# A change to a kernel

A Trainium2 kernel in raw Bass. Each change is traced through the code before it is run; then its result is given, and at the end why.

## The inputs

The reference program's inputs, by name, type and shape:

~~~text
x: float32 [64, 128, 128]
ctx_1024: float32 [64, 77, 128]
fside_BxSxS2_0: float32 [64, 128, 77]
mask_BxSxS2_ff0: float32 [64, 128, 77]
L0_attn_w_qkv: float32 [384, 128]
L0_attn_w_swiglu: float32 [256, 128]
L0_attn_w_out: float32 [128, 128]
L0_xattn_Wq: float32 [128, 128]
L0_xattn_bq: float32 [128]
L0_xattn_Wk: float32 [128, 128]
L0_xattn_bk: float32 [128]
L0_xattn_Wv: float32 [128, 128]
L0_xattn_bv: float32 [128]
L0_xattn_Wo: float32 [128, 128]
L0_xattn_bo: float32 [128]
L0_ffn_router_w: float32 [8, 128]
L0_ffn_expert_bias: float32 [8]
L0_ffn_w1: float32 [8, 256, 128]
L0_ffn_w3: float32 [8, 256, 128]
L0_ffn_w2: float32 [8, 128, 256]
L0_ffn_sw1: float32 [2, 256, 128]
L0_ffn_sw3: float32 [2, 256, 128]
L0_ffn_sw2: float32 [2, 128, 256]
L1_attn_W_in: float32 [128, 512]
L1_attn_b_in: float32 [512]
L1_attn_conv_w: float32 [256, 1, 4]
L1_attn_conv_b: float32 [256]
L1_attn_x_proj_w: float32 [256, 48]
L1_attn_dt_proj_w: float32 [16, 256]
L1_attn_dt_bias: float32 [256]
L1_attn_A_log: float32 [256, 16]
L1_attn_D_param: float32 [256]
L1_attn_W_out: float32 [256, 128]
L1_attn_b_out: float32 [128]
L1_xattn_Wq: float32 [128, 1024]
L1_xattn_bq: float32 [1024]
L1_xattn_Wk: float32 [128, 1024]
L1_xattn_bk: float32 [1024]
L1_xattn_Wv: float32 [128, 1024]
L1_xattn_bv: float32 [1024]
L1_xattn_Wo: float32 [1024, 128]
L1_xattn_bo: float32 [128]
L1_xattn_ln_gamma: float32 [128]
L1_xattn_ln_beta: float32 [128]
L1_ffn_w_gate: float32 [512, 128]
L1_ffn_w_up: float32 [512, 128]
L1_ffn_w_down: float32 [128, 512]
~~~

## The kernel

This version passes the check below. Parts that the changes do not touch are left out, as marked.

~~~python
from contextlib import ExitStack
import numpy as np
import concourse.bass as bass
from concourse import mybir
F32 = mybir.dt.float32
BF16 = mybir.dt.bfloat16
U32 = mybir.dt.uint32
ALU = mybir.AluOpType
ACT = mybir.ActivationFunctionType
AX = mybir.AxisListType
ds = bass.ds
B, T, D = 64, 128, 128
S2 = 77
GB = 4
NG = B // GB
GT = GB * T
ROW = D + 2
REGION = B * T
ET = 256
# ... lines 20 to 29 left out
        self.sem = sem
        self.per_pass = per_pass
    def at(self, done, k):
        return done * self.per_pass + k
def behind(i, n):
    return not isinstance(i, int) or i >= n
def clear_spent(core, sp):
    for signal in core.spent:
        sp.sem_clear(signal.sem)
class Core:
    to_whole = 1.5 * 2.0 ** 23
    def __init__(self, nc, ctx, ins, out):
        self.nc, self.ctx, self.ins, self.out = nc, ctx, ins, out
        self.spent, self.spent_ctx = [], ExitStack()
        self.own, self.own_ctx = [], ExitStack()
    def sb(self, name, shape, dt=F32):
        return self.ctx.enter_context(self.nc.sbuf_tensor(name, shape, dt))
# ... lines 47 to 49 left out
        self.own, self.own_ctx = [], ExitStack()
    def lasting(self, name, per_pass):
        return Signal(self.ctx.enter_context(self.nc.semaphore(name)), per_pass)
    def sig(self, name, per_pass=1):
        self.own.append(Signal(self.own_ctx.enter_context(self.nc.semaphore(name)), per_pass))
        return self.own[-1]
def setup(core):
    nc = core.nc
    with nc.Block() as block:
# ... lines 59 to 70 left out
        def _(pool):
# ... lines 72 to 74 left out
            nc.gpsimd.memset(core.minus_half[:, :], -0.5)
            nc.gpsimd.memset(core.euler[:, :], float(np.e))
            nc.gpsimd.memset(core.ln_eps[:, :], LN_EPS)
# ... lines 78 to 90 stand in the diff
    mean_odd, spread_odd = core.stats[:, :, 4], core.stats[:, :, 5]
    nc.vector.tensor_tensor(gap[:, :], mean_even, mean_odd, ALU.subtract)
    nc.vector.tensor_tensor(core.rstd[:, :], spread_even, spread_odd, ALU.add).then_inc(folded, 1)
    nc.vector.tensor_tensor(core.mean[:, :], mean_even, mean_odd, ALU.add)
    dve.wait_ge(folded, 8 * done + 1)
    nc.vector.scalar_tensor_tensor(gap[:, :], gap[:, :], half_n / 2.0, gap[:, :],
                                   ALU.mult, ALU.mult).then_inc(folded, 1)
    dve.wait_ge(folded, 8 * done + 2)
    nc.vector.tensor_tensor(core.rstd[:, :], core.rstd[:, :], gap[:, :], ALU.add).then_inc(folded, 1)
    dve.wait_ge(folded, 8 * done + 3)
    nc.vector.tensor_scalar(core.rstd[:, :], core.rstd[:, :], 1.0 / D, LN_EPS,
                            ALU.mult, ALU.add).then_inc(folded, 1)
    nc.vector.tensor_scalar(core.mean[:, :], core.mean[:, :], 0.5, None, ALU.mult)
    dve.wait_ge(core.rooted, done + 1)
    nc.vector.reciprocal(root[:, :], root[:, :]).then_inc(folded, 1)
    dve.wait_ge(folded, 8 * done + 5)
    nc.vector.tensor_tensor(turn[:, :], core.rstd[:, :], root[:, :], ALU.mult).then_inc(folded, 1)
    dve.wait_ge(folded, 8 * done + 6)
    nc.vector.scalar_tensor_tensor(turn[:, :], turn[:, :], -0.5, root[:, :],
                                   ALU.mult, ALU.mult).then_inc(folded, 1)
    dve.wait_ge(folded, 8 * done + 7)
    nc.vector.scalar_tensor_tensor(core.rstd[:, :], turn[:, :], 1.5, root[:, :],
                                   ALU.add, ALU.mult).then_inc(folded, 1)
def phase_aft(core):
    nc = core.nc
    x = core.x
    with ExitStack() as ctx:
        def sb(name, shape, dt=F32):
            return ctx.enter_context(nc.sbuf_tensor(name, shape, dt))
        def ps(name, shape, dt=F32):
            return ctx.enter_context(nc.psum_tensor(name, shape, dt))
        core.next_signals()
        def sig(name, per_pass=1):
            return core.sig(name, per_pass)
# ... lines 125 to 153 left out
        x_normed = sig("a_x_normed")
        x_turned = sig("a_x_turned")
# ... lines 156 to 180 left out
        measured = sig("a_measured")
        def on(g):
            return 0 <= g < NG
# ... lines 184 to 186 left out
        block = ctx.enter_context(nc.Block())
# ... lines 188 to 478 left out
        def sb(name, shape, dt=F32):
            return ctx.enter_context(nc.sbuf_tensor(name, shape, dt))
        def ps(name, shape, dt=F32):
            return ctx.enter_context(nc.psum_tensor(name, shape, dt))
        core.next_signals()
        def sig(name, per_pass=1):
            return core.sig(name, per_pass)
        shift = sb("b_shift", [128, B])
# ... lines 487 to 510 left out
        x_normed = sig("b_x_normed")
        bo_added = sig("b_bo_added")
        x_turned = sig("b_x_turned")
        xT_ready = sig("b_xT_ready")
# ... lines 515 to 521 left out
        lowered = sig("b_lowered")
# ... lines 523 to 526 left out
        pT_ready = sig("b_pT_ready", per)
# ... lines 528 to 530 left out
        x_steps = sig("b_x_steps", 2)
        def on(i, k):
            return not isinstance(i, int) or 0 <= i + k < B
# ... lines 534 to 536 left out
        block = ctx.enter_context(nc.Block())
# ... lines 538 to 781 left out
        core.y_dram = nc.dram_tensor("m_y_scratch", [2 * B * T, D], F32, kind="Internal").ap()
        core.tabled = core.lasting("tabled", 1)
        core.rows_scattered = [core.lasting(f"m_scattered{n}", 128) for n in range(5)]
        core.y_scattered = [core.lasting(f"e_scattered{n}", 32) for n in range(8)]
# ... lines 786 to 793 left out
        def sb(name, shape, dt=F32):
            return ctx.enter_context(nc.sbuf_tensor(name, shape, dt))
        def ps(name, shape, dt=F32):
            return ctx.enter_context(nc.psum_tensor(name, shape, dt))
        core.next_signals()
        def sig(name, per_pass=1):
            return core.sig(name, per_pass)
        ones = sb("m_ones", [128, 128])
        which = sb("m_which", [128, top_k, GB * routed])
        shift = sb("m_shift", [128, B])
# ... lines 804 to 820 left out
        index = sb("m_index", [128, slots, top_k * GB], U32)
# ... lines 822 to 841 left out
        shifted = sig("m_shifted", 2)
        x_normed = sig("m_x_normed")
        x_doubled = sig("m_x_doubled")
        ids_set = sig("m_ids_set")
        x_turned = sig("m_x_turned")
        xT_ready = sig("m_xT_ready")
# ... lines 848 to 859 left out
        core.shared_left = left
# ... lines 861 to 1148 left out
def run_experts(core, table, y_dram, block):
# ... lines 1150 to 1152 left out
    with ExitStack() as ctx:
        def sb(name, shape, dt=F32):
            return ctx.enter_context(nc.sbuf_tensor(name, shape, dt))
        def ps(name, shape, dt=F32):
            return ctx.enter_context(nc.psum_tensor(name, shape, dt))
        core.next_signals()
        def sig(name, per_pass=1):
            return core.sig(name, per_pass)
# ... lines 1161 to 1166 left out
        index = sb("e_index", [128, y_slots, lots], U32)
# ... lines 1168 to 1173 left out
        x_turned = sig("e_x_turned")
        xT_ready = sig("e_xT_ready")
# ... lines 1176 to 1346 left out
def phase_scan(core, block):
# ... lines 1348 to 1364 left out
    with ExitStack() as ctx:
        def sb(name, shape, dt=F32):
            return ctx.enter_context(nc.sbuf_tensor(name, shape, dt))
        def ps(name, shape, dt=F32):
            return ctx.enter_context(nc.psum_tensor(name, shape, dt))
        core.next_signals()
        def sig(name, per_pass=1):
            return core.sig(name, per_pass)
        tap_w = core.w["s_taps"]
        shift = sb("s_shift", [128, B])
# ... lines 1375 to 1394 left out
        f_ps = ps("s_f_ps", [128, 2, GT])
# ... lines 1396 to 1401 left out
        measured = sig("s_measured")
# ... lines 1403 to 1418 left out
        cleared = sig("s_cleared", 2)
        x_normed = sig("s_x_normed")
        bo_added = sig("s_bo_added")
        x_turned = sig("s_x_turned")
        xT_ready = sig("s_xT_ready")
# ... lines 1424 to 1445 left out
        summed = sig("s_summed", len(inline))
        y_ready = sig("s_y_ready")
        o_ready = sig("s_o_ready")
        x_steps = sig("s_x_steps")
# ... lines 1450 to 1455 left out
        lots = -(-B * S2 // 128)
        parts = 16 * 128 // 512
        lot_slots, stages = 3, 3
        lotT = sb("s_lotT", [128, lot_slots, 128])
# ... lines 1460 to 1466 stand in the diff
            if g < NG - 2:
# ... lines 1468 to 1994 left out
        def _(pe):
# ... lines 1996 to 2189 left out
            project_res(1, 1, 0)
# ... lines 2191 to 2197 stand in the diff
    per = heads // banks
# ... lines 2199 to 2201 left out
    begin, ahead_x, ahead_turn, ahead_k, ahead_v = 7, 5, 4, 7, 2
# ... lines 2203 to 2209 stand in the diff
        def sig(name, per_pass=1):
            return core.sig(name, per_pass)
# ... lines 2212 to 2223 left out
        inner_stats = sb("c_inner_stats", [128, 6])
# ... lines 2225 to 2231 stand in the diff
        vp_dram, lot_out = core.vp_dram, core.lot_out
        units = -(-B * S2 // 128) * heads * 128 // 512
        s_ps = ps("c_s_ps", [128, banks, 512])
        turn_ps = ps("c_turn_ps", [128, 2, 512])
        f_ps = ps("c_f_ps", [128, 2, 512])
# ... lines 2237 to 2244 left out
        x_normed = sig("c_x_normed")
        kept = sig("c_kept")
        front_ready = sig("c_front_ready")
        front_taken = sig("c_front_taken")
        scored = sig("c_scored")
        top_ready = sig("c_top_ready")
        lowered = sig("c_lowered")
# ... lines 2252 to 2255 left out
        pT_ready = sig("c_pT_ready", 3)
        y_ready = sig("c_y_ready")
        inner_steps = sig("c_inner_steps", 4)
        inner_eps = sig("c_inner_eps")
        inner_rstd = sig("c_inner_rstd")
        scaled = sig("c_scaled", 2)
        summed = sig("c_summed")
        measured = sig("c_measured")
# ... lines 2264 to 2269 stand in the diff
            for i in range(-begin, B + 2):
# ... lines 2271 to 2277 left out
        front = 0
        for i in range(-begin, B + 2):
# ... lines 2280 to 2284 left out
            for kind, what in here:
# ... lines 2286 to 2292 stand in the diff
                if g >= 2:
                    done = key_no[((g - 2) * GB + GB - 1, 3)]
                    sp.wait_ge(front_ready.sem, front_ready.at(done, 1))
# ... lines 2296 to 2299 left out
            def load_values(i):
                stored = min(units, (((i + 1) * S2 - 1) // 128 + 1) * heads * 128 // 512)
                for n, out in enumerate(lot_out):
                    sp.wait_ge(out.sem, out.at(-(-(stored - n) // len(lot_out)), 0))
# ... lines 2304 to 2307 left out
                whole = 128 * (lumps - 1)
                own = vp_dram[i * S2:(i + 1) * S2, :].rearrange("s (h d) -> (s h) d", d=128)
                sp.dma_start(vp[:, i % vp_slots, 0:lumps - 1, :],
                             own[0:whole, :].rearrange("(c p) d -> p c d", p=128)).then_inc(slot.sem, 16)
                sp.dma_start(vp[0:last_lump, i % vp_slots, lumps - 1, :], own[whole:rows, :]).then_inc(slot.sem, 16)
            def step(i):
                if (i + ahead_k + 3) % GB == 0 and on(i + ahead_k + 3):
# ... lines 2315 to 2327 stand in the diff
                pool.wait_ge(x_normed.sem, x_normed.at(i, 1))
                nc.gpsimd.tensor_tensor(x[:, i, :], xs[:, i % 2, :], core.w["c_bo"][:, :],
                                        ALU.add).then_inc(kept.sem, 1)
            def inner_root(i):
                pool.wait_ge(inner_steps.sem, inner_steps.at(i, 3))
                variance = inner_mv[:, i % 2, 1:2]
                nc.gpsimd.tensor_tensor(variance, variance, core.ln_eps[:, :], ALU.add).then_inc(inner_eps.sem, 1)
                pool.wait_ge(inner_eps.sem, inner_eps.at(i, 1))
                nc.gpsimd.tensor_tensor(variance, variance, core.minus_half[:, 0:1],
                                        ALU.pow).then_inc(inner_rstd.sem, 1)
            def gamma_beta(i):
                pool.wait_ge(inner_steps.sem, inner_steps.at(i, 1))
# ... lines 2340 to 2353 left out
            def first_root(g):
                own = slice(g * GB, (g + 1) * GB)
                pool.wait_ge(first_steps.sem, first_steps.at(g, 2))
                variance = first_mv[:, own, 1]
                nc.gpsimd.tensor_tensor(variance, variance, core.ln_eps[:, :].broadcast_to([128, GB]),
# ... lines 2359 to 2368 stand in the diff
                    gamma_beta(i - 1)
# ... lines 2370 to 2375 left out
            nc.gpsimd.tensor_tensor(beta_less_bo[:, :], core.w["c_beta"][:, :], core.w["c_bo"][:, :], ALU.subtract)
# ... lines 2377 to 2382 stand in the diff
                act.wait_ge(front_ready.sem, front_ready.at(x_no[i], 1))
                if i >= xT_slots:
                    act.wait_ge(scored.sem, scored.at(i - xT_slots, 1))
                nc.scalar.activation(xT[:, i % xT_slots, :], f_ps[:, x_no[i] % 2, 0:128],
                                     ACT.Copy, bias=1.0).then_inc(front_taken.sem, 1)
            def take_key(u, n):
# ... lines 2389 to 2393 left out
                nc.scalar.activation(k[:, g % 2, h, :], f_ps[:, mine % 2, 0:GB * S2], ACT.Identity,
                                     bias=core.key_bias[:, h:h + 1]).then_inc(front_taken.sem, 1)
# ... lines 2396 to 2401 left out
            def exp(i):
                act.wait_ge(lowered.sem, lowered.at(i, 1))
                nc.scalar.activation(p[:, i % p_slots, :, :], p[:, i % p_slots, :, :], ACT.Exp,
                                     scale=dk ** -0.5).then_inc(exped.sem, 1)
            def copy_p(i, r):
# ... lines 2407 to 2409 left out
                if r < 2:
                    nc.scalar.activation(pT[:, i % 2, 4 * r:4 * r + 4, :],
                                         turn_ps[:, r, :].rearrange("p (c t) -> p c t", t=128),
                                         ACT.Copy).then_inc(pT_ready.sem, 1)
                else:
# ... lines 2415 to 2420 stand in the diff
                    copy_p(i, 0)
# ... lines 2422 to 2425 left out
                take(middle)
# ... lines 2427 to 2434 stand in the diff
                for el in range(g * GB, (g + 1) * GB):
                    last = nc.vector.bn_stats(core.stats[:, el, :], x[:, el, :])
# ... lines 2437 to 2492 left out
            def round_weights():
# ... lines 2494 to 2504 left out
                for n, w in enumerate(ternary_of):
                    last = nc.vector.tensor_scalar(w[:, :], w[:, :], core.to_whole, 1.0, ALU.subtract, ALU.min)
# ... lines 2507 to 2509 left out
                    nc.vector.tensor_scalar(core.ternary[:, n, :], w[:, :], -1.0, None, ALU.max)
# ... lines 2511 to 2516 stand in the diff
                    first_stats(el // GB + 2)
                if el >= 0 and on(el + 2 * GB) and el % GB == 2:
                    first_fold(el // GB + 2)
# ... lines 2520 to 2524 left out
                if on(i - 1):
# ... lines 2526 to 2533 stand in the diff
                    sum_weights()
# ... lines 2535 to 2537 left out
            first_fold(0)
# ... lines 2539 to 2546 stand in the diff
                if number >= 2:
                    pe.wait_ge(front_taken.sem, front_taken.at(number - 2, 1))
            def turn_x(i):
                pe.wait_ge(x_normed.sem, x_normed.at(i, 1))
# ... lines 2551 to 2578 left out
            def turn_p(i, r):
# ... lines 2580 to 2586 left out
                else:
                    pe.wait_ge(pT_ready.sem, pT_ready.at(i, 1))
# ... lines 2589 to 2592 left out
            def mix(i):
                slot = vp_in[i % vp_slots]
                pe.wait_ge(slot.sem, slot.at(i // vp_slots, 32))
                pe.wait_ge(pT_ready.sem, pT_ready.at(i, 3))
                for c in range(lumps):
# ... lines 2598 to 2603 stand in the diff
                    score(i + 2)
# ... lines 2605 to 2614 left out
                if i == -4:
# ... lines 2616 to 2623 stand in the diff
    inner = inner_blocks * 128
    pairs = B // 2
    half_n = D // 2
    with ExitStack() as ctx:
        def sb(name, shape, dt=F32):
            return ctx.enter_context(nc.sbuf_tensor(name, shape, dt))
        def ps(name, shape, dt=F32):
            return ctx.enter_context(nc.psum_tensor(name, shape, dt))
        core.next_signals()
# ... lines 2633 to 2645 stand in the diff
        h_scale = sb("q_h_scale", [128, 2, 2])
# ... lines 2647 to 2649 left out
        stats = sb("q_stats", [128, GB, 6])
        mean = sb("q_mean", [128, GB])
        gap = sb("q_gap", [128, GB])
        spread = sb("q_spread", [128, GB])
        rstd = sb("q_rstd", [128, GB])
# ... lines 2655 to 2657 left out
        u_ps = ps("q_u_ps", [128, 2, inner])
# ... lines 2659 to 2665 stand in the diff
        scaled = sig("q_scaled")
        xq_ready = sig("q_xq_ready")
        x_turned = sig("q_x_turned")
        xT_ready = sig("q_xT_ready")
        gu_ready = sig("q_gu_ready", 2)
# ... lines 2671 to 2683 left out
        stored = sig("q_stored", 16)
# ... lines 2685 to 2693 stand in the diff
                sp.wait_ge(result_ready.sem, result_ready.at(g, 1))
# ... lines 2695 to 2698 left out
        def _(pool):
            def finish(g):
# ... lines 2701 to 2720 left out
                nc.gpsimd.tensor_tensor(offset[:, :], mean[:, :], rstd[:, :], ALU.mult).then_inc(fin_steps.sem, 1)
# ... lines 2722 to 2729 left out
                finish(g)
# ... lines 2731 to 2761 stand in the diff
                                     scale=x_back[:, g % 2, 2 * s + e, 0:1]).then_inc(silu_ready.sem, 1)
            def rescale_h(k, s, e):
                act.wait_ge(h_steps.sem, h_steps.at(k, 4))
                nc.scalar.activation(h[:, s, e, :], h[:, s, e, :], ACT.Identity, bias=whole[:, 0:1],
                                     scale=h_scale[:, s, e:e + 1]).then_inc(rescaled.sem, 1)
            def copy_h(k, e):
# ... lines 2768 to 2770 left out
                nc.scalar.activation(hqT[:, e, :], hT_ps[e], ACT.Copy).then_inc(hT_ready.sem, 1)
            def step(g):
                for s in range(2):
                    k = 2 * g + s
                    for e in range(2):
                        if on(k, 1):
# ... lines 2777 to 2819 stand in the diff
                dve.wait_ge(silu_ready.sem, silu_ready.at(k, e + 1))
                if behind(k, 2):
                    dve.wait_ge(hq_ready.sem, hq_ready.at(k - 2, e + 1))
                nc.vector.scalar_tensor_tensor(h[:, s, e, :], u_ps[:, e, :], x_back[:, g % 2, 2 * s + e, 1:2],
# ... lines 2824 to 2826 left out
                nc.vector.tensor_reduce(h_top[:, s, e:e + 1], h[:, s, e, :], AX.X, ALU.max,
                                        apply_absolute_value=True).then_inc(h_steps.sem, 1)
# ... lines 2829 to 2861 left out
            def step(g):
                for s in range(2):
                    k = 2 * g + s
                    for e in range(2):
                        if on(k, 1):
                            product(k + 1, g + s, 1 - s, e)
                        if on(k, 0):
# ... lines 2869 to 2896 stand in the diff
                nc.tensor.matmul(g_ps[:, e, :], xqT[:, g % 2, 2 * s + e, :], ternary[:, 0, :], start=True, stop=True)
                nc.tensor.matmul(u_ps[:, e, :], xqT[:, g % 2, 2 * s + e, :], ternary[:, 1, :],
# ... lines 2899 to 2904 stand in the diff
                    cols = slice(128 * b, 128 * (b + 1))
                    last = nc.tensor.transpose(hT_ps[e][:, cols], hq[:, e, cols], ident16[:, :])
# ... lines 2907 to 2912 stand in the diff
                    cols = slice(128 * b, 128 * (b + 1))
                    last = nc.tensor.matmul(o_ps[:, 128 * e:128 * (e + 1)], hqT[:, e, cols], ternary[:, 2, cols],
                                            start=(b == 0), stop=(b == inner_blocks - 1))
                last.then_inc(o_ready.sem, 1)
# ... lines 2917 to 2923 stand in the diff
# ... lines 2924 to 2930 left out
def build(nc, ins, out):
    with ExitStack() as ctx:
        core = Core(nc, ctx, ins, out)
        core.x = core.sb("x", [128, B, 128])
        core.stats = core.sb("stats", [128, B, 6])
        core.mean = core.sb("mean", [128, B])
        core.rstd = core.sb("rstd", [128, B])
        core.stat_gap = core.sb("stat_gap", [128, B])
        core.stat_root = core.sb("stat_root", [128, B])
        core.stat_turn = core.sb("stat_turn", [128, B])
        core.minus_half = core.sb("minus_half", [128, B])
        core.euler = core.sb("euler", [128, 32])
        core.ln_eps = core.sb("ln_eps", [128, 1])
        core.neg_rate = core.sb("neg_rate", [128, 2, 16])
        core.rms_eps = core.sb("rms_eps", [128, 2 * GB])
        core.key_bias = core.sb("key_bias", [128, 16])
        core.decay_rate = core.sb("s_decay_rate", [128, 2, 16])
        core.tap_sum = core.sb("s_tap_sum", [128, 2])
        core.conv_bias = core.sb("s_conv_bias", [128, 2])
        core.early = core.sb("s_early", [128, 2, 3])
        core.skip_w = core.sb("s_skip_w", [128, 2, 128])
        core.folded = ctx.enter_context(nc.semaphore("folded"))
        core.rooted = ctx.enter_context(nc.semaphore("rooted"))
        core.rows_dram = nc.dram_tensor("m_rows_scratch", [FILLS * 128 * FILL_ROWS, ROW], F32, kind="Internal").ap()
        core.filled = Landed(ctx.enter_context(nc.semaphore("filled")), FILLS)
        core.x_early = [Landed(ctx.enter_context(nc.semaphore(f"x_early{g}")), 1) for g in range(EARLY)]
        core.w = {}
        core.landed = {phase: Landed(ctx.enter_context(nc.semaphore(f"weights_{phase}")), len(names))
                       for phase, names in WEIGHTS.items()}
# ... lines 2960 to 2967 left out
        core.fill = layer0.enter_context(nc.sbuf_tensor("fill", [128, FILL_ROWS, ROW], F32))
        core.ident, core.upper = core.w["ident"], core.w["upper"]
# ... lines 2970 to 2977 left out
        core.ident16 = core.sb("q_ident16", [128, 128], BF16)
# ... lines 2979 to 2986 stand in the diff
    def __init__(self, sem, count):
        self.sem = sem
        self.value = 16 * count
# ... lines 2990 to 3080 left out
~~~

## The check

Each version is built for the chip and then run in the instruction-level simulator with its race detector on. The run must end, and the outputs must be finite and agree with the reference within bounds. A version can fail by a data race, a semaphore race, a deadlock, NaN or inf, wrong values, a read of memory that it has not written, or a refusal by the build. The simulator fills memory that was never written with NaN and refuses most reads of bytes that still belong to an earlier tile.

## Change 1, to the kernel above

~~~diff
--- before.py
+++ after.py
@@ -78,13 +78,13 @@
             nc.gpsimd.memset(core.rms_eps[:, 0:GB], 4 * RMS_EPS)
             nc.gpsimd.memset(core.rms_eps[:, GB:2 * GB], RMS_EPS)
 def root_of_spread(core, act, name):
-    done = "abc".index(name)
+    done = "ab".index(name)
     act.wait_ge(core.folded, 8 * done + 4)
     core.nc.scalar.activation(core.stat_root[:, :], core.rstd[:, :], ACT.Sqrt).then_inc(core.rooted, 1)
 def finish_statistics(core, dve, name):
     nc = core.nc
     half_n = D // 2
-    done = "abc".index(name)
+    done = "ab".index(name)
     folded = core.folded
     gap, root, turn = core.stat_gap, core.stat_root, core.stat_turn
     mean_even, spread_even = core.stats[:, :, 1], core.stats[:, :, 2]
@@ -1460,7 +1460,7 @@
         stage = sb("s_stage", [128, stages, 512])
         core.vp_dram = nc.dram_tensor("c_vp_scratch", [B * S2, 16 * 128], F32, kind="Internal").ap()
         lot_in = [sig(f"s_lot_in{n}", 16) for n in range(lot_slots)]
-        core.lot_out = [sig(f"s_lot_out{n}", 16) for n in range(stages)]
+        core.lot_out = [core.lasting(f"s_lot_out{n}", 16) for n in range(stages)]
         lot_made = sig("s_lot_made")
         lot_taken = sig("s_lot_taken")
         def slots_of(g):
@@ -2191,7 +2191,7 @@
             project_res(1, 1, 1)
             around(pe, body)
             project_out(NG - 1, 1)
-def phase_cross1(core):
+def phase_cross1(core, block):
     nc = core.nc
     x = core.x
     heads, dk, banks = 16, 64, 4
@@ -2203,7 +2203,7 @@
     p_slots, xT_slots, vp_slots = 2, 4, 3
     with ExitStack() as ctx:
         def sb(name, shape, dt=F32):
-            return ctx.enter_context(nc.sbuf_tensor(name, shape, dt))
+            return core.late_ctx.enter_context(nc.sbuf_tensor(name, shape, dt))
         def ps(name, shape, dt=F32):
             return ctx.enter_context(nc.psum_tensor(name, shape, dt))
         core.next_signals()
@@ -2225,7 +2225,12 @@
         inner_mv = sb("c_inner_mv", [128, 2, 2])
         spare = sb("c_spare", [128, 1])
         first_mv = sb("c_first_mv", [128, B, 2])
+        late_shift = sb("c_late_shift", [128, GB])
+        row_mv, shift = core.row_mv, core.shift
+        x_top, x_scale, x_back = core.x_top, core.x_scale, core.x_back
+        x_scaled, xq, xqT = core.x_scaled, core.xq, core.xqT
         ones = sb("c_ones", [128, 128])
+        silu_first = sb("c_silu_first", [128, 1])
         w_sum = sb("c_w_sum", [128, 3])
         w_scale = sb("c_w_scale", [128, 3])
         ternary_of = [core.w[name] for name in ("q_wg", "q_wu", "q_wd")]
@@ -2264,6 +2269,30 @@
         first_steps = sig("c_first_steps", 2)
         first_eps = sig("c_first_eps")
         first_rstd = sig("c_first_rstd")
+        late_folded = sig("c_late_folded")
+        late_eps = sig("c_late_eps")
+        late_rstd = sig("c_late_rstd")
+        late_product = sig("c_late_product")
+        late_shifted = sig("c_late_shifted")
+        early_normed = sig("c_early_normed")
+        early_steps = sig("c_early_steps", 3)
+        early_back = sig("c_early_back")
+        early_scaled = sig("c_early_scaled")
+        early_whole = sig("c_early_whole")
+        early_turned = sig("c_early_turned")
+        early_copied = sig("c_early_copied")
+        core.late_shifted, core.late_folded = late_shifted, late_folded
+        core.early_copied, core.early_back = early_copied, early_back
+        core.early_normed, core.early_steps, core.early_scaled = early_normed, early_steps, early_scaled
+        core.early_whole, core.early_turned = early_whole, early_turned
+        core.last_lowered, core.last_inner = lowered, inner_steps
+        core.last_turned = pT_ready
+        core.cross_measured, core.cross_summed = measured, summed
+        normed_at = {24: 0, 28: 1, 32: 2, 36: 3}
+        peak_at = {26: 0, 30: 1, 46: 2}
+        rescale_at = {40: 0, 61: 1}
+        whole_at = {42: 0, 62: 1}
+        turned_at = {60: 0, 63: 1}
         def on(i):
             return 0 <= i < B
         def over_steps(step):
@@ -2286,7 +2315,6 @@
                 {"key": key_no, "x": x_no}[kind][what] = front
                 front += 1
             plan[i] = (here[:1], here[1:3], here[3:])
-        block = ctx.enter_context(nc.Block())
         @block.sync
         def _(sp):
             def load_group(g):
@@ -2315,13 +2343,12 @@
                     load_group((i + ahead_k + 3) // GB)
                 if on(i + ahead_v):
                     load_values(i + ahead_v)
+            clear_spent(core, sp)
             load_group(0)
             for name in WEIGHTS["q"]:
                 sp.dma_start(core.w[name][:], core.ins[name]).then_inc(core.landed["q"].sem, 16)
             for i in range(-begin, B + 2):
                 step(i)
-            clear_spent(core, sp)
-            sp.wait_ge(core.landed["q"].sem, core.landed["q"].value)
         @block.gpsimd
         def _(pool):
             def keep(i):
@@ -2359,10 +2386,26 @@
                                         ALU.add).then_inc(first_eps.sem, 1)
                 pool.wait_ge(first_eps.sem, first_eps.at(g, 1))
                 nc.gpsimd.tensor_tensor(variance, variance, core.minus_half[:, own], ALU.pow).then_inc(first_rstd.sem, 1)
+            def late_root(g):
+                own = slice(g * GB, (g + 1) * GB)
+                variance = row_mv[:, own, 1]
+                pool.wait_ge(late_folded.sem, late_folded.at(g, 1))
+                nc.gpsimd.tensor_tensor(variance, variance, core.ln_eps[:, :].broadcast_to([128, GB]),
+                                        ALU.add).then_inc(late_eps.sem, 1)
+                pool.wait_ge(late_eps.sem, late_eps.at(g, 1))
+                nc.gpsimd.tensor_tensor(variance, variance, core.minus_half[:, own], ALU.pow).then_inc(late_rstd.sem, 1)
+                pool.wait_ge(late_rstd.sem, late_rstd.at(g, 1))
+                nc.gpsimd.tensor_tensor(late_shift[:, :], row_mv[:, own, 0], variance,
+                                        ALU.mult).then_inc(late_product.sem, 1)
+                pool.wait_ge(late_product.sem, late_product.at(g, 1))
+                nc.gpsimd.tensor_scalar(shift[:, own], late_shift[:, :], -1.0, None,
+                                        ALU.mult).then_inc(late_shifted.sem, 1)
             def step(i):
                 el = i + ahead_x
                 if el >= 0 and on(el + 2 * GB) and el % GB == 3:
                     first_root(el // GB + 2)
+                if i >= GB + 2 and (i - 2) % GB == 0:
+                    late_root((i - 2) // GB - 1)
                 if on(i + ahead_x):
                     keep(i + ahead_x)
                 if on(i - 1):
@@ -2377,6 +2420,7 @@
             nc.gpsimd.memset(core.whole[:, :], core.to_whole)
             nc.gpsimd.memset(ones[:, :], 1.0).then_inc(ones_ready.sem, 1)
             over_steps(step)
+            late_root(NG - 1)
         @block.scalar
         def _(act):
             def take_x(i):
@@ -2415,6 +2459,24 @@
                     nc.scalar.activation(pT[:, i % 2, lumps - 2, :], turn_ps[:, 0, 0:128], ACT.Copy)
                     nc.scalar.activation(pT[0:last_lump, i % 2, lumps - 1, :], turn_ps[0:last_lump, 0, 128:256],
                                          ACT.Copy).then_inc(pT_ready.sem, 1)
+            def early_normalise(g):
+                act.wait_ge(late_shifted.sem, late_shifted.at(g, 1))
+                for i in range(g * GB, (g + 1) * GB):
+                    last = nc.scalar.activation(x[:, i, :], x[:, i, :], ACT.Identity, bias=shift[:, i:i + 1],
+                                                scale=row_mv[:, i, 1:2])
+                last.then_inc(early_normed.sem, 1)
+            def early_rescale(g):
+                act.wait_ge(early_steps.sem, early_steps.at(g, 3))
+                if g == 1:
+                    act.wait_ge(early_whole.sem, early_whole.at(0, 1))
+                for j in range(GB):
+                    last = nc.scalar.activation(x_scaled[:, j, :], x[:, g * GB + j, :], ACT.Identity,
+                                                bias=core.whole[:, 0:1], scale=x_scale[:, g % 2, j:j + 1])
+                last.then_inc(early_scaled.sem, 1)
+            def early_copy(g):
+                act.wait_ge(early_turned.sem, early_turned.at(g, 1))
+                nc.scalar.activation(xqT[:, g, :, :].rearrange("p b t -> p (b t)"), f_ps[:, g, :],
+                                     ACT.Copy).then_inc(early_copied.sem, 1)
             def step(i):
                 early, middle, late = plan[i]
                 if on(i):
@@ -2427,8 +2489,14 @@
                 if on(i + 2):
                     exp(i + 2)
                 take(late)
+                if i in normed_at:
+                    early_normalise(normed_at[i])
+                if i in rescale_at:
+                    early_rescale(rescale_at[i])
+                if i in turned_at:
+                    early_copy(turned_at[i])
             over_steps(step)
-            root_of_spread(core, act, "c")
+            nc.scalar.activation(silu_first[:, :], core.ln_eps[:, :], ACT.Silu)
         @block.vector
         def _(dve):
             def first_stats(g):
@@ -2511,6 +2579,32 @@
             def measure(i):
                 dve.wait_ge(summed.sem, summed.at(i, 1))
                 nc.vector.bn_stats(core.stats[:, i, :], x[:, i, :]).then_inc(measured.sem, 1)
+            def late_fold(g):
+                dve.wait_ge(measured.sem, measured.at(g * GB + GB - 1, 1))
+                for el in range(g * GB, (g + 1) * GB):
+                    last = nc.vector.bn_aggr(row_mv[:, el, :], core.stats[:, el, :])
+                last.then_inc(late_folded.sem, 1)
+            def early_peak(g):
+                dve.wait_ge(early_normed.sem, early_normed.at(g, 1))
+                nc.vector.tensor_reduce(x_top[:, g % 2, :], x[:, g * GB:(g + 1) * GB, :], AX.X, ALU.max,
+                                        apply_absolute_value=True).then_inc(early_steps.sem, 1)
+                dve.wait_ge(early_steps.sem, early_steps.at(g, 1))
+                nc.vector.tensor_scalar(x_top[:, g % 2, :], x_top[:, g % 2, :], 1e-5, 1.0 / 127.0, ALU.max,
+                                        ALU.mult).then_inc(early_steps.sem, 1)
+                dve.wait_ge(early_steps.sem, early_steps.at(g, 2))
+                if g == 2:
+                    dve.wait_ge(early_scaled.sem, early_scaled.at(0, 1))
+                nc.vector.reciprocal(x_scale[:, g % 2, :], x_top[:, g % 2, :]).then_inc(early_steps.sem, 1)
+            def back_of_first():
+                nc.vector.tensor_tensor(x_back[:, 0, :, :], x_top[:, 0, :].unsqueeze(2).broadcast_to([128, GB, 2]),
+                                        core.w_mean[:, 0:2].unsqueeze(1).broadcast_to([128, GB, 2]),
+                                        ALU.mult).then_inc(early_back.sem, 1)
+            def whole_of(g):
+                dve.wait_ge(early_scaled.sem, early_scaled.at(g, 1))
+                if g == 1:
+                    dve.wait_ge(early_turned.sem, early_turned.at(0, 1))
+                nc.vector.tensor_scalar(xq[:, :, :], x_scaled[:, :, :], core.to_whole, 127.0, ALU.subtract,
+                                        ALU.min).then_inc(early_whole.sem, 1)
             def step(i):
                 el = i + ahead_x
                 if el >= 0 and on(el + 2 * GB) and el % GB == 0:
@@ -2526,8 +2620,16 @@
                     inner_norm(i - 1)
                 if on(i + 2):
                     sums(i + 2)
-                if on(i - 2):
+                if on(i - 2) and i - 2 < B - 1:
                     measure(i - 2)
+                if i >= GB + 2 and (i - 2) % GB == 0:
+                    late_fold((i - 2) // GB - 1)
+                if i in peak_at:
+                    early_peak(peak_at[i])
+                if i == 44:
+                    back_of_first()
+                if i in whole_at:
+                    whole_of(whole_at[i])
                 if on(i):
                     inner_sum(i)
                 if i == -5:
@@ -2539,8 +2641,6 @@
             first_stats(1)
             first_fold(1)
             over_steps(step)
-            dve.wait_ge(measured.sem, measured.at(B - 1, 1))
-            finish_statistics(core, dve, "c")
         @block.tensor
         def _(pe):
             def follow(number):
@@ -2598,6 +2698,13 @@
                     last = nc.tensor.matmul(y_ps, pT[0:width(c), i % 2, c, :], vp[0:width(c), i % vp_slots, c, :],
                                             start=(c == 0), stop=(c == lumps - 1))
                 last.then_inc(y_ready.sem, 1)
+            def early_turn(g):
+                pe.wait_ge(early_whole.sem, early_whole.at(g, 1))
+                pe.wait_ge(front_taken.sem, front_taken.at(front - 1, 1))
+                for j in range(GB):
+                    last = nc.tensor.matmul(f_ps[:, g, 128 * j:128 * (j + 1)], xq[:, j, :], core.ident16[:, :],
+                                            start=True, stop=True)
+                last.then_inc(early_turned.sem, 1)
             def step(i):
                 early, middle, late = plan[i]
                 if on(i + 2):
@@ -2616,8 +2723,10 @@
                     pe.wait_ge(ones_ready.sem, ones_ready.at(0, 1))
                     pe.wait_ge(prep_steps.sem, prep_steps.at(0, 1))
                     nc.tensor.matmul(sum_ps, ones[:, :], w_sum[:, :], start=True, stop=True).then_inc(sum_ready.sem, 1)
+                if i in turned_at:
+                    early_turn(turned_at[i])
             over_steps(step)
-def phase_quantised(core):
+def phase_quantised(core, block):
     nc = core.nc
     x = core.x
     inner_blocks = 4
@@ -2633,13 +2742,9 @@
         def sig(name, per_pass=1):
             return core.sig(name, per_pass)
         ident16, ternary, w_mean, whole = core.ident16, core.ternary, core.w_mean, core.whole
-        shift = sb("q_shift", [128, B])
-        x_top = sb("q_x_top", [128, 2, GB])
-        x_scale = sb("q_x_scale", [128, 2, GB])
-        x_back = sb("q_x_back", [128, 2, GB, 2])
-        x_scaled = sb("q_x_scaled", [128, GB, 128])
-        xq = sb("q_xq", [128, GB, 128], BF16)
-        xqT = sb("q_xqT", [128, 2, GB, 128], BF16)
+        shift, row_mv = core.shift, core.row_mv
+        x_top, x_scale, x_back = core.x_top, core.x_scale, core.x_back
+        x_scaled, xq, xqT = core.x_scaled, core.xq, core.xqT
         silu = sb("q_silu", [128, 2, inner])
         h = sb("q_h", [128, 2, 2, inner])
         h_top = sb("q_h_top", [128, 2, 2])
@@ -2659,7 +2764,6 @@
         hT_ps = [ps(f"q_hT_ps{e}", [128, 2 * inner], BF16)[:, 0:inner] for e in range(2)]
         xT_ps = ps("q_xT_ps", [128, 2 * GB * 128], BF16)[:, 0:GB * 128]
         o_ps = ps("q_o_ps", [128, 512])
-        shifted = sig("q_shifted")
         x_normed = sig("q_x_normed")
         x_steps = sig("q_x_steps", 3)
         back_ready = sig("q_back_ready")
@@ -2685,9 +2789,8 @@
         def on(k, d, count=pairs):
             return 0 <= k + d < count
         def around(eng, step):
-            for g in range(-4, NG + 2):
+            for g in range(-1, NG + 2):
                 step(g)
-        block = ctx.enter_context(nc.Block())
         @block.sync
         def _(sp):
             for g in range(NG):
@@ -2731,31 +2834,33 @@
         @block.scalar
         def _(act):
             def normalise(g):
-                if g == 0:
-                    act.wait_ge(shifted.sem, shifted.at(0, 1))
+                act.wait_ge(core.late_shifted.sem, core.late_shifted.at(g, 1))
                 for i in range(g * GB, (g + 1) * GB):
                     last = nc.scalar.activation(x[:, i, :], x[:, i, :], ACT.Identity, bias=shift[:, i:i + 1],
-                                                scale=core.rstd[:, i:i + 1])
+                                                scale=row_mv[:, i, 1:2])
                 last.then_inc(x_normed.sem, 1)
             def rescale_x(g):
-                act.wait_ge(x_steps.sem, x_steps.at(g, 3))
-                act.wait_ge(x_normed.sem, x_normed.at(g, 1))
-                if g >= 1:
-                    act.wait_ge(xq_ready.sem, xq_ready.at(g - 1, 1))
+                if g >= 3:
+                    act.wait_ge(x_steps.sem, x_steps.at(g - 3, 3))
+                    act.wait_ge(xq_ready.sem, xq_ready.at(g - 3, 1))
+                else:
+                    act.wait_ge(core.early_steps.sem, core.early_steps.at(g, 3))
+                    act.wait_ge(core.early_whole.sem, core.early_whole.at(g - 1, 1))
                 for j in range(GB):
                     last = nc.scalar.activation(x_scaled[:, j, :], x[:, g * GB + j, :], ACT.Identity,
                                                 bias=whole[:, 0:1], scale=x_scale[:, g % 2, j:j + 1])
                 last.then_inc(scaled.sem, 1)
             def copy_x(g):
-                act.wait_ge(x_turned.sem, x_turned.at(g, 1))
-                if g >= 2:
-                    act.wait_ge(gu_ready.sem, gu_ready.at(2 * (g - 2) + 1, 2))
+                act.wait_ge(x_turned.sem, x_turned.at(g - 2, 1))
+                act.wait_ge(gu_ready.sem, gu_ready.at(2 * (g - 2) + 1, 2))
                 nc.scalar.activation(xqT[:, g % 2, :, :].rearrange("p b t -> p (b t)"), xT_ps,
                                      ACT.Copy).then_inc(xT_ready.sem, 1)
             def gate(k, g, s, e):
                 act.wait_ge(gu_ready.sem, gu_ready.at(k, e + 1))
-                if s == 0 and e == 0:
-                    act.wait_ge(back_ready.sem, back_ready.at(g, 1))
+                if s == 0 and e == 0 and g >= 1:
+                    act.wait_ge(back_ready.sem, back_ready.at(g - 1, 1))
+                elif s == 0 and e == 0:
+                    act.wait_ge(core.early_back.sem, core.early_back.at(0, 1))
                 if behind(k, 1):
                     act.wait_ge(produced.sem, produced.at(k - 1, e + 1))
                 nc.scalar.activation(silu[:, e, :], g_ps[:, e, :], ACT.Silu,
@@ -2777,43 +2882,59 @@
                             gate(k + 1, g + s, 1 - s, e)
                         if on(k, 0):
                             rescale_h(k, s, e)
-                    if s == 0 and on(g, 2, NG):
+                    if s == 0 and g >= 0 and on(g, 2, NG):
                         rescale_x(g + 2)
-                    if s == 1 and on(g, 4, NG):
+                    if s == 1 and g >= 0 and on(g, 4, NG):
                         normalise(g + 4)
                     if on(k, 0):
                         copy_h(k, 0)
-                    if s == 1 and on(g, 2, NG):
+                    if s == 1 and g >= 0 and on(g, 2, NG):
                         copy_x(g + 2)
                     if on(k, 0):
                         copy_h(k, 1)
             around(act, step)
         @block.vector
         def _(dve):
-            nc.vector.scalar_tensor_tensor(shift[:, :], core.mean[:, :], -1.0, core.rstd[:, :],
-                                           ALU.mult, ALU.mult).then_inc(shifted.sem, 1)
+            def measure_last():
+                dve.wait_ge(core.cross_summed.sem, core.cross_summed.at(B - 1, 1))
+                nc.vector.bn_stats(core.stats[:, B - 1, :], x[:, B - 1, :]).then_inc(core.cross_measured.sem, 1)
+            def fold_last():
+                dve.wait_ge(core.cross_measured.sem, core.cross_measured.at(B - 1, 1))
+                for el in range(B - GB, B):
+                    last = nc.vector.bn_aggr(row_mv[:, el, :], core.stats[:, el, :])
+                last.then_inc(core.late_folded.sem, 1)
             def peak_x(g):
-                dve.wait_ge(x_normed.sem, x_normed.at(g, 1))
+                if g >= 4:
+                    dve.wait_ge(x_normed.sem, x_normed.at(g - 4, 1))
+                else:
+                    dve.wait_ge(core.early_normed.sem, core.early_normed.at(g, 1))
                 nc.vector.tensor_reduce(x_top[:, g % 2, :], x[:, g * GB:(g + 1) * GB, :], AX.X, ALU.max,
                                         apply_absolute_value=True).then_inc(x_steps.sem, 1)
-                dve.wait_ge(x_steps.sem, x_steps.at(g, 1))
+                dve.wait_ge(x_steps.sem, x_steps.at(g - 3, 1))
                 nc.vector.tensor_scalar(x_top[:, g % 2, :], x_top[:, g % 2, :], 1e-5, 1.0 / 127.0, ALU.max,
                                         ALU.mult).then_inc(x_steps.sem, 1)
-                dve.wait_ge(x_steps.sem, x_steps.at(g, 2))
-                if g >= 2:
-                    dve.wait_ge(scaled.sem, scaled.at(g - 2, 1))
+                dve.wait_ge(x_steps.sem, x_steps.at(g - 3, 2))
+                if g >= 4:
+                    dve.wait_ge(scaled.sem, scaled.at(g - 4, 1))
+                else:
+                    dve.wait_ge(core.early_scaled.sem, core.early_scaled.at(1, 1))
                 nc.vector.reciprocal(x_scale[:, g % 2, :], x_top[:, g % 2, :]).then_inc(x_steps.sem, 1)
             def back_x(g):
-                dve.wait_ge(x_steps.sem, x_steps.at(g, 2))
+                if g >= 3:
+                    dve.wait_ge(x_steps.sem, x_steps.at(g - 3, 2))
+                else:
+                    dve.wait_ge(core.early_steps.sem, core.early_steps.at(g, 2))
                 if g >= 2:
                     dve.wait_ge(silu_ready.sem, silu_ready.at(2 * g - 3, 2))
                 nc.vector.tensor_tensor(x_back[:, g % 2, :, :], x_top[:, g % 2, :].unsqueeze(2).broadcast_to([128, GB, 2]),
                                         w_mean[:, 0:2].unsqueeze(1).broadcast_to([128, GB, 2]),
                                         ALU.mult).then_inc(back_ready.sem, 1)
             def whole_x(g):
-                dve.wait_ge(scaled.sem, scaled.at(g, 1))
-                if g >= 1:
-                    dve.wait_ge(x_turned.sem, x_turned.at(g - 1, 1))
+                dve.wait_ge(scaled.sem, scaled.at(g - 2, 1))
+                if g >= 3:
+                    dve.wait_ge(x_turned.sem, x_turned.at(g - 3, 1))
+                else:
+                    dve.wait_ge(core.early_turned.sem, core.early_turned.at(1, 1))
                 nc.vector.tensor_scalar(xq[:, :, :], x_scaled[:, :, :], core.to_whole, 127.0, ALU.subtract,
                                         ALU.min).then_inc(xq_ready.sem, 1)
             def product(k, g, s, e):
@@ -2869,28 +2990,39 @@
                             whole_h(k, s, e)
                     if on(k, 1):
                         scales_h(k + 1, 1 - s)
-                    if s == 0 and on(g, 1, NG):
+                    if s == 0 and g >= 0 and on(g, 1, NG):
                         back_x(g + 1)
-                    if s == 1 and on(g, 3, NG):
+                    if s == 1 and g >= 0 and on(g, 3, NG):
                         peak_x(g + 3)
+                    if k == -1:
+                        measure_last()
+                    if k == 0:
+                        fold_last()
                     if on(k, -1):
                         leave(k - 1, g - 1 + s, 1 - s)
                     if on(k, 1):
                         back_h(k + 1, 1 - s)
-                    if s == 0 and on(g, 2, NG):
+                    if s == 0 and g >= 0 and on(g, 2, NG):
                         whole_x(g + 2)
             around(dve, step)
         @block.tensor
         def _(pe):
             def turn_x(g):
-                pe.wait_ge(xq_ready.sem, xq_ready.at(g, 1))
-                if behind(g, 1):
-                    pe.wait_ge(xT_ready.sem, xT_ready.at(g - 1, 1))
+                pe.wait_ge(xq_ready.sem, xq_ready.at(g - 2, 1))
+                if g >= 3:
+                    pe.wait_ge(xT_ready.sem, xT_ready.at(g - 3, 1))
+                else:
+                    pe.wait_ge(core.early_copied.sem, core.early_copied.at(1, 1))
                 for j in range(GB):
                     last = nc.tensor.transpose(xT_ps[:, 128 * j:128 * (j + 1)], xq[:, j, :], ident16[:, :])
                 last.then_inc(x_turned.sem, 1)
             def up(k, g, s, e):
-                pe.wait_ge(xT_ready.sem, xT_ready.at(g, 1))
+                if g >= 2:
+                    pe.wait_ge(xT_ready.sem, xT_ready.at(g - 2, 1))
+                else:
+                    pe.wait_ge(core.early_copied.sem, core.early_copied.at(g, 1))
+                if k == 0:
+                    pe.wait_ge(core.last_lowered.sem, core.last_lowered.at(B - 1, 1))
                 if behind(k, 1):
                     pe.wait_ge(silu_ready.sem, silu_ready.at(k - 1, e + 1))
                     pe.wait_ge(produced.sem, produced.at(k - 1, e + 1))
@@ -2899,6 +3031,9 @@
                                  start=True, stop=True).then_inc(gu_ready.sem, 1)
             def turn_h(k, e):
                 pe.wait_ge(hq_ready.sem, hq_ready.at(k, e + 1))
+                if k == 0 and e == 0:
+                    pe.wait_ge(core.last_turned.sem, core.last_turned.at(B - 1, 3))
+                    pe.wait_ge(core.last_inner.sem, core.last_inner.at(B - 1, 1))
                 if behind(k, 1):
                     pe.wait_ge(hT_ready.sem, hT_ready.at(k - 1, e + 1))
                 for b in range(inner_blocks):
@@ -2907,6 +3042,8 @@
                 last.then_inc(h_turned.sem, 1)
             def down(k, e):
                 pe.wait_ge(hT_ready.sem, hT_ready.at(k, e + 1))
+                if k == 0 and e == 0:
+                    pe.wait_ge(core.early_copied.sem, core.early_copied.at(1, 1))
                 if behind(k, 1):
                     pe.wait_ge(added.sem, added.at(k - 1, 2))
                 for b in range(inner_blocks):
@@ -2917,7 +3054,7 @@
             def step(g):
                 for s in range(2):
                     k = 2 * g + s
-                    if s == 1 and on(g, 2, NG):
+                    if s == 1 and g >= 0 and on(g, 2, NG):
                         turn_x(g + 2)
                     for e in range(2):
                         if on(k, 2):
@@ -2979,8 +3116,18 @@
         core.ternary = core.sb("q_ternary", [128, 3, 512], BF16)
         core.w_mean = core.sb("q_w_mean", [128, 3])
         core.whole = core.sb("q_whole", [128, 1])
-        phase_cross1(core)
-        phase_quantised(core)
+        core.row_mv = core.sb("q_row_mv", [128, B, 2])
+        core.shift = core.sb("q_shift", [128, B])
+        core.x_top = core.sb("q_x_top", [128, 2, GB])
+        core.x_scale = core.sb("q_x_scale", [128, 2, GB])
+        core.x_back = core.sb("q_x_back", [128, 2, GB, 2])
+        core.x_scaled = core.sb("q_x_scaled", [128, GB, 128])
+        core.xq = core.sb("q_xq", [128, GB, 128], BF16)
+        core.xqT = core.sb("q_xqT", [128, 2, GB, 128], BF16)
+        core.late_ctx = ctx.enter_context(ExitStack())
+        with nc.Block() as block:
+            phase_cross1(core, block)
+            phase_quantised(core, block)
         core.spent_ctx.close()
         core.own_ctx.close()
 class Landed:
~~~

### Trace

1. Hunks in order.
- `"ab".index`: counters `folded`/`rooted` lose pass c.
- `core.lot_out`: now `core.lasting`, still per_pass 16.
- `phase_cross1(core, block)`: its SBUF goes to `core.late_ctx`; PSUM stays on the local `ctx`.
- New SBUF `late_shift`, `silu_first`; twelve new signals; schedules `normed_at`, `peak_at`, `rescale_at`, `whole_at`, `turned_at`.
- SP: `clear_spent` moves to the front; the closing wait on `landed["q"]` goes.
- Pool: `late_root`. ACT: `early_normalise`, `early_rescale`, `early_copy`, a Silu; `root_of_spread` goes. DVE: `late_fold`, `early_peak`, `back_of_first`, `whole_of`; `finish_statistics` goes; `measure` stops at 62. PE: `early_turn` into `f_ps`.
- Quantised phase: shared buffers, `around` from -1, shifted indices, `measure_last`, `fold_last`, new PSUM hand-over waits.
- `build`: both phases in one Block.

2. Clears. Can the early `clear_spent` hit a signal still needed? The spent signals at that point should be the scan's. `load_values` waits on `lot_out`, which is now lasting and so not in `spent`; `at(done, 0)` still gives 16*done. The body of `next_signals` is partly left out. If the quantised phase reuses cleared scan semaphores, the clear precedes `load_group(0)` on SP, and that load feeds the keys, hence `front_ready`, `scored`, `lowered` and everything later. The order is by dependency.

3. Removed statistics. Pass c loses `root_of_spread` on ACT and `finish_statistics` on DVE together, so no wait on `rooted` remains without its increment. The quantised phase used `core.mean` and `core.rstd` in `shifted` and `normalise`; both now use `shift` and `row_mv`.

4. Late statistics. At i=6, `measure(4)` runs and then `late_fold(0)` waits `measured.at(3,1)`, issued at i=5. Groups 0 to 14 fold at i=6,10,...,62; at 62, g=14 needs element 59. The last group needs 60..63: `measure(62)` runs at i=64, `measure_last` covers 63 at k=-1, `fold_last` covers the group at k=0. That makes sixteen `late_folded` increments, all by DVE in order. Pool's `late_root(NG - 1)` takes the sixteenth.

5. Does Pool's `late_root` at step i block something DVE needs before `late_fold`? DVE does `inner_norm(i - 1)`, then `measure(i - 2)`, then the fold. Pool calls `gamma_beta(i - 1)` after `late_root` in the same step. If `inner_norm(i - 1)` waited on that call, there would be a cycle. The body of `inner_norm` and most of `gamma_beta` are left out. The lag of `measure(i - 2)` behind `gamma_beta(i - 1)` suggests that Pool finishes the sum, with `inner_norm` needing only the root; `inner_root(i)` waits `inner_steps.at(i, 3)`, which `inner_sum(i)` can give in the same step. No printed line shows a cycle; this stays a residual risk.

6. `late_root` operands. `row_mv[:, own, 1]` is [128,4], `ln_eps` is broadcast to [128,4], `minus_half[:, own]` matches, and all lie in SBUF. Each read of a previous Pool result has its wait: `late_eps`, `late_rstd`, `late_product`. `late_shift` is reused by the next group only after that group's `late_rstd` wait, whose increment comes after the old read on Pool.

7. Early normalisation. At i=24 `early_normalise(0)` waits `late_shifted.at(0,1)`, produced at Pool step 6; at 36 group 3 needs Pool step 18. It overwrites x rows already read by bn_stats, which `late_fold` awaited. `core.whole` is set by Pool before its steps, so `late_shifted` covers the bias in `early_rescale` too.

8. Early buffers, by hand.
- `x_top`/`x_scale` slot 0: peak 0 at 26, rescale 0 at 40, back at 44, peak 2 at 46, which waits `early_scaled.at(0,1)` before the reciprocal. Slot 1: peak 1 at 30, rescale 1 at 61; `peak_x(3)` waits `early_scaled.at(1,1)`.
- `x_scaled`: filled at 40, read by `whole_of(0)` at 42, refilled at 61 after `early_whole.at(0,1)`.
- `xq`: written at 42, turned at 60, rewritten at 62 after `early_turned.at(0,1)`, turned at 63.
Does this hang? ACT's copy at the end of 60 waits PE's end of 60; DVE's 62 waits ACT's 61; PE's 63 waits DVE's 62; ACT's 63 waits PE's 63. Each looks back or to an earlier point of that step.

9. `early_turn` in PSUM. It waits `front_taken.at(front - 1, 1)`, all `front` increments. With `ahead_turn` = 4, element 63 is turned at 59, so every take can precede the end of step 60. Four start=True matmuls of 128 columns share a bank. The Trainium skill's page on PSUM says a first matmul clears written bits, not data, so disjoint non-accumulating blocks survive. bf16 against `ident16` gives fp32, which ACT copies to bf16 `xqT`.

10. PSUM hand-over. The cross phase has `s_ps` four banks, `turn_ps` two, `f_ps` two. The quantised phase, with g_ps of the same size as `u_ps` (its line is left out), has 2+2+2+1+1 in that order. So g/u lie on `s_ps`, hT on `turn_ps`, `xT_ps` and `o_ps` on `f_ps`. `up` at k=0 waits `last_lowered.at(B - 1, 1)`; `turn_h` waits `last_turned.at(B - 1, 3)` and `last_inner.at(B - 1, 1)`; `turn_x(2)` and `down` wait `early_copied.at(1, 1)`. The Trainium skill's PSUM page demands guarding by bank × quadrant between engines, and these waits do that, provided `y_ps`, whose definition is left out, lies in `turn_ps`.

11. Shifted indices.
- `rescale_x(2)` waits `early_steps.at(2,3)` and `early_whole.at(1,1)`; `rescale_x(3)` waits `x_steps.at(0,3)` from `peak_x(3)` and `xq_ready.at(0,1)` from `whole_x(2)`.
- `copy_x(2)`: `x_turned.at(0,1)` and `gu_ready.at(1,2)`, the last reader of `xqT` slot 0. A middle one, `copy_x(9)`: `x_turned.at(7,1)`, `gu_ready.at(15,2)`. The last, g=15: 13 and k=27, of group 13.
- `normalise` runs 4..15, twelve increments; `peak_x(15)` waits `x_normed.at(11,1)`.
- `back_x(1)` gives `back_ready` 1, which `gate` at g=1 awaits as `at(0,1)`; g=0 uses `early_back`.
No off-by-one appears.

12. First trips from g=-1. PE `up(0)` at k=-2, ACT `gate(0)` at k=-1, DVE `measure_last` at k=-1. At g=0: ACT `rescale_x(2)`, DVE `whole_x(2)`, PE `turn_x(2)` at s=1, ACT `copy_x(2)` at s=1, and `up(4)` at g=1 takes `xT_ready.at(0,1)`. The g >= 0 tests keep the already made groups out. The order advances.

13. Lost barrier. `ternary` is written by DVE early, and `up` waits a late DVE `lowered`. The removed `landed["q"]` wait leaves the consumers to the DVE weight code, which is left out. SBUF for both phases is live together; the total cannot be formed, while the visible q buffers are small.

14. Weighing. Every printed hand-over has a matching wait. The riskiest new access is the reuse of cross PSUM banks inside one Block, closed by the `last_lowered`, `last_turned`, `last_inner` and `early_copied` waits. Residual doubts are the hidden Pool/DVE ordering, space, and `y_ps`. The forecast is a pass.

Verdict before the run: it passes the check (chance of passing: 77 in 100).

### Result

The version passed the check. It also gave the right result on a Trainium2 chip.

## Why change 1 passed

A near version failed with a semaphore race:

~~~text
SemaphoreRace: PE (I-38399) increments semaphore 158:q_o_ready from 0 to 1 but is not ordered after SP (I-28212), which cleared it: on hardware the increment may land before that and be discarded.
~~~

From that version to this one:

~~~diff
--- before.py
+++ after.py
@@ -1461,5 +1461,5 @@
         core.vp_dram = nc.dram_tensor("c_vp_scratch", [B * S2, 16 * 128], F32, kind="Internal").ap()
         lot_in = [sig(f"s_lot_in{n}", 16) for n in range(lot_slots)]
-        core.lot_out = [sig(f"s_lot_out{n}", 16) for n in range(stages)]
+        core.lot_out = [core.lasting(f"s_lot_out{n}", 16) for n in range(stages)]
         lot_made = sig("s_lot_made")
         lot_taken = sig("s_lot_taken")
@@ -2344,4 +2344,5 @@
                 if on(i + ahead_v):
                     load_values(i + ahead_v)
+            clear_spent(core, sp)
             load_group(0)
             for name in WEIGHTS["q"]:
@@ -2349,5 +2350,4 @@
             for i in range(-begin, B + 2):
                 step(i)
-            clear_spent(core, sp)
         @block.gpsimd
         def _(pool):
~~~

The riskiest point is `clear_spent(core, sp)` now that both phases share one `with nc.Block() as block`. Before, each phase had its own `ctx.enter_context(nc.Block())`, and the end of the cross phase's Block likely ordered its closing clear before the quantised signals.

In the near version the clear still stood after SP's last `step(i)`. PE is a separate queue, and nothing in `down` waits for SP's tail. The message names the pair: PE's increment of `158:q_o_ready` from 0 to 1, not ordered after the SP instruction that cleared it. The rule is the message's: an increment not ordered after the clear may land first and be discarded.

In the passing version the clear comes before `load_group(0)` on SP. That load likely feeds the keys, then `front_ready`, `scored` and `lowered`. PE's `up` at k=0 waits `core.last_lowered.at(B - 1, 1)`, so `o_ready` increments are ordered after the clear.

Moving it forward has a price: `load_values` still waits on the scan's `lot_out` afterwards. `core.lasting` keeps those signals out of `core.spent`, so their counts survive. An early clear with `sig` for `lot_out` was not run.

The trace in hindsight. The forecast was right. Step 2 decided it: it placed the clear ahead of `load_group(0)` and saw that `lot_out`, now lasting, is not among the cleared signals. 

Step 2 rested on the left-out body of `next_signals` and the left-out load chain; the message confirms that a quantised signal uses a cleared semaphore. Step 14 ranked the PSUM hand-over as riskiest and left the clear out, though the near version failed at the clear.

Steps 5, 10 and 13 rested on left-out lines. The pass settles, for the simulator, that Pool and DVE do not lock, that the `y_ps` banks do not conflict and that SBUF suffices; the chip run gave the right result too.

To carry over. When two phases are merged into one Block, check that every semaphore clear is ordered before the first increment that reuses the semaphore, and that no signal in the cleared list is still waited on after the clear.
